# A change to a kernel

A Trainium2 kernel in raw Bass. Each change is traced through the code before it is run; then its result is given, and at the end why.

## The inputs

From the reference program:

~~~python
kernel_name = 'mk_gps_d2_gnn_r8_0c73e1'
~~~

The reference program's inputs, by name, type and shape:

~~~text
x: float32 [6250, 256]
src: int32 [200000]
dst: int32 [200000]
L0_gnn_W: float32 [256, 64]
L0_gnn_b: float32 [64]
L0_gnn_a_src: float32 [4, 64]
L0_gnn_a_dst: float32 [4, 64]
L0_mix_w_qkv: float32 [768, 256, 5]
L0_mix_bn_gamma: float32 [768]
L0_mix_bn_beta: float32 [768]
L0_mix_w_dw: float32 [768, 1, 5]
L0_mix_w_pw: float32 [768, 32, 1]
L0_mix_w_res: float32 [256, 512, 1]
L0_mix_b_res: float32 [256]
L0_ffn_Wg: float32 [256, 8]
L0_ffn_bg: float32 [8]
L0_ffn_bias: float32 [8]
L0_ffn_W1: float32 [8, 256, 512]
L0_ffn_b1: float32 [8, 512]
L0_ffn_W2: float32 [8, 512, 256]
L0_ffn_b2: float32 [8, 256]
L1_gnn_W: float32 [256, 256]
L1_gnn_attn_fc: float32 [4, 128]
L1_gnn_ln_gamma: float32 [256]
L1_gnn_ln_beta: float32 [256]
L1_gnn_ffn_w: float32 [256, 256]
L1_gnn_ffn_b: float32 [256]
L1_mix_Wqkv: float32 [256, 768]
L1_mix_Wproj: float32 [256, 256]
L1_mix_bproj: float32 [256]
L1_mix_ln_g: float32 [256]
L1_mix_ln_b: float32 [256]
L1_mix_Wg1: float32 [256, 64]
L1_mix_bg1: float32 [64]
L1_mix_Wg2: float32 [64, 256]
L1_mix_bg2: float32 [256]
L1_ffn_Wr: float32 [256, 8]
L1_ffn_br: float32 [8]
L1_ffn_W1: float32 [8, 256, 256]
L1_ffn_b1: float32 [8, 256]
L1_ffn_g1: float32 [8, 256]
L1_ffn_be1: float32 [8, 256]
L1_ffn_m1: float32 [8, 256]
L1_ffn_v1: float32 [8, 256]
L1_ffn_W2: float32 [8, 256, 256]
L1_ffn_b2: float32 [8, 256]
L1_ffn_g2: float32 [8, 256]
L1_ffn_be2: float32 [8, 256]
L1_ffn_m2: float32 [8, 256]
L1_ffn_v2: float32 [8, 256]
L1_ffn_Wo: float32 [8, 256, 256]
L1_ffn_bo: float32 [8, 256]
~~~

## The kernel

This version passes the check below. Parts that the changes do not touch are left out, as marked.

~~~python
import itertools
import math
import numpy as np
import concourse.bass as bass
from concourse import mybir
from contextlib import ExitStack, contextmanager
F32 = mybir.dt.float32
BF16 = mybir.dt.bfloat16
I32 = mybir.dt.int32
U32 = mybir.dt.uint32
ALU = mybir.AluOpType
ACT = mybir.ActivationFunctionType
AX = mybir.AxisListType
ds = bass.ds
P = 128
N = 6250
NT = -(-N // P)
LAST = N - (NT - 1) * P
# ... lines 19 to 21 left out
EJ = EC + 1
KT = 8
STEP_RING = 4
SPREAD_RING = 2
PAIR_STEPS = -(-EJ // KT)
# ... lines 27 to 36 stand in the diff
HALF2 = NTP // 2
AW = 260
BIG = 1.0e30
HEADROOM = 60.0
# ... lines 41 to 45 left out
class Chain:
# ... lines 47 to 57 left out
    def end(self):
        assert self.turn is None or self.n == self.per, (self.n, self.per)
# ... lines 60 to 83 left out
def stage_constants(nc, g, ctx):
    def sb(name, shape, dt=F32):
        return ctx.enter_context(nc.sbuf_tensor(name, shape, dt))
    g.iota_row = sb("iota_row", [P, P])
    g.lane = sb("lane", [P, 1])
    g.ident = sb("ident", [P, P])
    g.before = sb("before", [P, P])
# ... lines 91 to 94 left out
    with stage(nc) as own:
        made = own.enter_context(semaphore(nc, "iotas_made"))
        chain = own.enter_context(semaphore(nc, "const_chain"))
        with nc.Block() as block:
# ... lines 99 to 106 left out
            def _(dve):
                dve.wait_ge(made, 3)
                nc.vector.tensor_scalar(g.ident[:, :], g.iota_row[:, :], g.lane[:, :], None, ALU.is_equal)
                nc.vector.tensor_scalar(g.ident_h[:, :], g.iota_row[:, :], g.lane[:, :], None, ALU.is_equal)
                nc.vector.memset(g.never[:, :], -BIG)
                nc.vector.tensor_scalar(g.before[:, :], g.iota_row[:, :], g.lane[:, :], None, ALU.is_gt)
KEY_BASE = 0x40000000
COL_BITS = 13
# ... lines 115 to 120 stand in the diff
    M = 6
    PART = 10
    XS = 4
    SUMS, SQUARES, ROOT, LENGTH, LOG, FIRST, TILES_AT, LAST_SLOT = 0, 7, 14, 16, 18, 20, 22, 42
# ... lines 125 to 130 left out
    def enter(self, own):
# ... lines 132 to 144 left out
        self.ps_x = own.enter_context(nc.psum_tensor("ps_x0", [P, 512], F32))
        self.ps_r = own.enter_context(nc.psum_tensor("ps_r0", [P, 512], F32))
        self.ps_c = own.enter_context(nc.psum_tensor("ps_moment", [P, 2, 512], F32))
# ... lines 148 to 209 left out
    def scalar(self, act, s):
# ... lines 211 to 247 left out
        if self.TILES_AT <= s < self.LAST_SLOT:
            for i in self.tiles(s):
                if i + 1 < NTP:
                    norm(i + 1)
                if i < NTP:
                    act.wait_ge(self.turned, i + 1)
                    nc.scalar.copy(g.xt[:, :, i * P:(i + 1) * P], self.ps_x[:, 0:D].rearrange("p (c n) -> p c n", c=2)).then_inc(self.staged, 1)
# ... lines 255 to 257 left out
    def tensor(self, pe, s):
# ... lines 259 to 269 left out
        if self.TILES_AT <= s < self.LAST_SLOT:
            for i in self.tiles(s):
                if i < NTP:
# ... lines 273 to 275 left out
                    for c in range(2):
                        last = nc.tensor.transpose(self.ps_x[:, c * P:(c + 1) * P], self.xs[:, i % self.XS, c * P:(c + 1) * P], g.ident[:, :])
                    last.then_inc(self.turned, 1)
                if i >= 1:
# ... lines 280 to 288 left out
                    if t < NT:
                        rows = LAST if t == NT - 1 else P
# ... lines 291 to 293 left out
                        for c in range(2):
                            last = nc.tensor.matmul(self.ps_c[:, c, 0:D + 1], self.shifted[0:rows, t % 2, c * P:(c + 1) * P],
                                                    self.shifted[0:rows, t % 2, :], start=(t == 0), stop=(t == NT - 1))
                        last.then_inc(self.covered, 1)
    def vector(self, dve, s):
        nc, g = self.nc, self.g
        n, f, inv_f, q, lo, hi, small, scl, rstd = self.n, self.f, self.inv_f, self.q, self.lo, self.hi, self.small, self.scl, self.rstd
        if s == 2:
            dve.wait_ge(self.loaded, 80)
            nc.vector.tensor_copy(self.eye_a[:, 0:64], g.ident[0:64, 0:64]).then_inc(self.wide, 1)
# ... lines 304 to 347 left out
def stage_sort(nc, g, x, src, dst, guest):
# ... lines 349 to 366 left out
    with stage(nc) as own:
# ... lines 368 to 373 left out
        keys = [sb("keys_a", [P, SORTED]), sb("keys_b", [P, SORTED])]
        junk = sb("below_sign", [P, 2, 2 * PAIRS], BF16)
# ... lines 376 to 380 left out
        start_i = sb("start_i", [P, SINGLES], I32)
        odd_i = sb("odd_i", [P, SINGLES], I32)
        tile_of = sb("start_tile", [P, SINGLES])
        odd = sb("start_odd", [P, SINGLES])
        single_no = sb("single_no", [P, SINGLES])
        lane_of = sb("group_lane", [P, GROUPS])
        tile_hot = sb("tile_hot_s", [P, GROUPS, SINGLES])
        block_of = sb("block_of", [P, ENTRIES])
        end_col = sb("end_col", [NT, 1])
        own_pad = sb("own_pad_row", [P, 1])
        pair_no = sb("pair_no", [NT, PAIRS])
        past = junk[0:NT, 1, :].bitcast(F32)
        turned_keys = (dsts[:, 0:12 * P].bitcast(F32), junk[:, 0, 0:2 * P].bitcast(F32))
        ps = own.enter_context(nc.psum_tensor("ps_keys", [P, 4, 512], F32))
        rows_t = srcs[:, 0:GROUPS * P // 2].bitcast(BF16).rearrange("p (q n) -> p q n", n=P)
        list_turned, list_kept, list_out, listed = sem("list_turned"), sem("list_kept"), sem("list_out"), sem("listed")
        key_turned, key_kept, fetched, hot_made = sem("key_turned"), sem("key_kept"), sem("singles_fetched"), sem("start_hot_made")
        guest.enter(own)
        ps_a, ps_t, ps_b = guest.ps_r, guest.ps_x, guest.ps_c
# ... lines 400 to 406 left out
        at = [0, 0]
# ... lines 408 to 411 left out
        with nc.allow_non_contiguous_dma(reason="small columns"), nc.Block() as block:
            @block.sync
            def _(sp):
                sp.wait_ge(cleared, 2)
                sp.dma_start(srcs[:, 0:EC], src[0:EC * P].rearrange("(p j) -> p j", p=P)).then_inc(loaded, 16)
                sp.dma_start(dsts[:, 0:EC], dst[0:EC * P].rearrange("(p j) -> p j", p=P)).then_inc(loaded, 16)
                sp.dma_start(srcs[0:ER, EC:EJ], src[EC * P:E].rearrange("(p j) -> p j", j=1)).then_inc(loaded, 16)
# ... lines 419 to 430 stand in the diff
                nc.gpsimd.iota(edge_of[:, :], pattern=[[-P, NT]], base=1 - P, channel_multiplier=0,
                               allow_small_or_imprecise_dtypes=True).then_inc(iotas, 1)
                nc.gpsimd.iota(lane_i[:, :], pattern=[[0, 1]], base=0, channel_multiplier=1).then_inc(iotas, 1)
                nc.gpsimd.iota(single_no[:, :], pattern=[[1, SINGLES]], base=0, channel_multiplier=0,
# ... lines 435 to 437 left out
                nc.gpsimd.iota(pair_no[:, :], pattern=[[2 * P, PAIRS]], base=P - 1, channel_multiplier=0,
# ... lines 439 to 442 left out
            def _(act):
# ... lines 444 to 451 left out
                for n, (what, k, _) in enumerate(steps):
                    for h in range(2):
                        to = keys[now[h]]
                        for c, (g0, g1) in enumerate(CHUNKS[h]):
                            lo, hi = g0 * P, g1 * P
                            act.wait_ge(turned[h], 2 * n + c + 1)
                            of = ps[:, 2 * h + c, 0:hi - lo]
                            if what == "plain":
                                last = nc.scalar.copy(to[:, lo:hi], of)
                            elif k < 13:
                                v = to[:, lo:hi].rearrange("p (h f l) -> p h f l", f=4, l=1 << (k - 7))
                                u = of.rearrange("p (h f l) -> p h f l", f=4, l=1 << (k - 7))
                                nc.scalar.copy(v[:, :, 0:4:3, :], u[:, :, 0:4:3, :])
# ... lines 465 to 470 left out
                        now[h] = (now[h] + length + 1) % 2
                        guest.scalar(act, 2 * n + h)
                for c, (g0, g1) in enumerate(LISTS):
# ... lines 474 to 483 stand in the diff
                    pe.wait_ge(done[h], n + 1)
                    for c, (g0, g1) in enumerate(CHUNKS[h]):
                        for q in range(g0, g1):
                            last = nc.tensor.transpose(ps[:, 2 * h + c, (q - g0) * P:(q - g0 + 1) * P],
                                                       keys[of][:, q * P:(q + 1) * P], g.ident[:, :])
                        last.then_inc(turned[h], 1)
                now = [0, 0]
                for n, (what, k, _) in enumerate(steps):
                    for h in range(2):
# ... lines 493 to 498 left out
                        if n == 0 and h == 1:
                            pe.wait_ge(ends, 1)
                            nc.tensor.transpose(ps_t[0:NT, 0:P], cum[:, :], g.ident[:, :]).then_inc(ends_t, 1)
                        if n == 2 and h == 0:
                            pe.wait_ge(past_ready, 1)
                            for c in range(2):
                                last = nc.tensor.matmul(ps_b[:, c, 0:PAIRS // 2], g.ones[0:NT, :],
                                                        past[:, c * (PAIRS // 2):(c + 1) * (PAIRS // 2)], start=True, stop=True)
# ... lines 507 to 510 left out
                for h in range(2):
                    pe.wait_ge(done[h], len(steps) + 1)
                    for c in (2 * h, 2 * h + 1):
                        g0, g1 = LISTS[c]
                        for q in range(g0, g1):
                            last = nc.tensor.transpose(ps[:, c, (q - g0) * P:(q - g0 + 1) * P], keys[now[h]][:, q * P:(q + 1) * P], g.ident[:, :])
                        last.then_inc(key_turned, 1)
                    for c in (2 * h, 2 * h + 1):
                        pe.wait_ge(key_kept, c + 1)
                        for q in range(*LISTS[c]):
# ... lines 521 to 531 stand in the diff
                link = Chain(dve, chain)
                sgn = parity[:, 0:1]
                now = [0, 0]
                phase = [0, 0]
# ... lines 536 to 562 left out
                assert len(run_levels) % 2 == 0
                def run_level(h, i):
                    (lo, hi), (k, bit), (of, to) = SPANS[h], run_levels[i], (keys[i % 2], keys[1 - i % 2])
# ... lines 566 to 581 left out
                def merge(h, bits):
                    lo, hi = SPANS[h]
                    for bit in bits:
                        link(exchange(keys[now[h]], keys[1 - now[h]], lo, hi, bit))
# ... lines 586 to 592 left out
                def entry_blocks(s):
                    if s == 2:
                        dve.wait_ge(ends_t, 1)
                        link(nc.vector.tensor_copy(end_col[:, :], ps_t[0:NT, 0:1]))
# ... lines 597 to 603 stand in the diff
                def list_edges(lo, hi, key, part, down):
                    row, edge = part.bitcast(I32), key.bitcast(I32)
                    col, loc = g.col_idx[:, lo:hi], g.row_loc[:, lo:hi]
                    nc.vector.tensor_single_scalar(col, edge, (1 << COL_BITS) - 1, ALU.bitwise_and)
# ... lines 608 to 614 stand in the diff
                        link(nc.vector.tensor_tensor(two, two, down.unsqueeze(2).to_broadcast([P, (hi - lo) // 2, 2]), ALU.add))
                    link(nc.vector.scalar_tensor_tensor(part, loc, float(1 - P), loc, ALU.add, ALU.mult))
                    link(nc.vector.tensor_scalar(part, part, float(P), own_pad[:, 0:1], ALU.mult, ALU.min))
                    link(nc.vector.tensor_tensor(col, col, part, ALU.max))
# ... lines 619 to 621 left out
                def real_keys(lo, hi):
                    a, b = keys[0][:, lo:hi].bitcast(I32), keys[1][:, lo:hi].bitcast(I32)
                    link(nc.vector.tensor_scalar(a, srcs[:, lo:hi], COL_BITS, KEY_BASE, ALU.logical_shift_left, ALU.bitwise_or))
                    link(nc.vector.tensor_tensor(b, a, dsts[:, lo:hi], ALU.bitwise_or))
                def sign_keys(lo, hi):
                    link(nc.vector.tensor_scalar(keys[0][:, lo:hi], keys[1][:, lo:hi], sgn, None, ALU.mult))
# ... lines 628 to 636 left out
                link(nc.vector.memset(keys[1][:, EJ:SORTED].bitcast(I32), LAST_KEY))
# ... lines 638 to 640 left out
                link(nc.vector.tensor_scalar(cum[:, :], ps_a[:, 0:NT], -0.5, 0.5 * P * EJ, ALU.mult, ALU.add))
                dve.sem_inc(ends, 1)
                link(nc.vector.tensor_copy(start_i[:, :], cum[:, 0:SINGLES]))
                link(nc.vector.tensor_single_scalar(start_i[:, :], start_i[:, :], 7, ALU.logical_shift_right))
# ... lines 645 to 651 stand in the diff
                    if k == TOP:
                        ready(0)
                        ready(1)
                        of, to = keys[now[0]], keys[1 - now[0]]
# ... lines 656 to 668 left out
                        for h in range(2):
                            ready(h)
                            merge(h, reversed(range(7)))
# ... lines 672 to 683 stand in the diff
    ENDING = STEPS - (TURNS - 1) * STEP_RING
    VW = width - 4
    PARTS = 3
# ... lines 687 to 689 left out
    with stage(nc) as own:
# ... lines 691 to 694 left out
        got = sb("got", [P, STEP_RING, KT, width])
        st_idx = sb("st_idx", [P, STEP_RING, KT], I32)
        spread = sb("spread", [P, SPREAD_RING, KT * P], BF16)
        hot = sb("hot", [P, 2, KT, P])
        hot_t = sb("hot_t", [P, 2, KT, P], BF16)
        weighted = sb("weighted", [P, 2, KT, AW])
        z = sb("z", [P, KT, 4])
        z2 = sb("z2", [P, KT, 4])
        row_score = sb("row_score", [P, KT, SC])
# ... lines 704 to 708 left out
        weights = ps_w[:, 0:KT * 4].rearrange("p (k c) -> p k c", c=4)
        SP = PARTS * SC
        scores = ps_s[:, 0:KT * SP].rearrange("p (k a) -> p k a", a=SP)
        BEHIND = KT * SP
        count_to = ps_s[:, BEHIND:BEHIND + P]
        high, peak = (ps_s[:, BEHIND + P + k * KT * 4:BEHIND + P + (k + 1) * KT * 4].rearrange("p (k c) -> p k c", c=4) for k in range(2))
# ... lines 715 to 719 left out
        gathered = [sem(f"gathered{r}") for r in range(STEP_RING)]
        last_in = [sem(f"last_in{r}") for r in range(STEP_RING)]
        guest.enter(own)
        block = own.enter_context(nc.Block())
        def blocks_of(pair, count, engine):
            _, values = nc.values_load_multi_w_load_instructions(
                g.pair_block[0:1, ds(pair, count)], engines=(engine,), min_val=0, max_val=NT - 1,
                skip_runtime_bounds_check_because="stage_sort bounds every block number by NT - 1 before it is listed")
            return values
        def later(turn, r, by):
            return turn + (r + by) // STEP_RING, (r + by) % STEP_RING
        def exists(last, r, by):
            return not last or r + by < ENDING
# ... lines 733 to 743 stand in the diff
            return range(entries(i) // 2, entries(i))
        def all_turns(eng, one_turn):
            guest.phase = "first"
            one_turn(0, True, False)
            for lo, hi, guest.phase in guest.spans:
# ... lines 749 to 756 left out
        def _(pool):
            def gather(turn, r, first):
                j = turn * STEP_RING + r
                pool.wait_ge(idx_staged, j + 1)
                if not first:
                    pool.wait_ge(scaled, j - (STEP_RING - 1))
                if not first or r > 1:
                    t, q = (turn, r - 2) if r > 1 else (turn - 1, STEP_RING + r - 2)
                    pool.wait_ge(gathered[q], t * (16 * (KT - 1)) + 16 * (KT - 1))
                pool.nop(nofuse=True)
                for k in range(KT):
                    pool.indirect_dma_start(got[:, r, k, :], None, table,
                                            bass.IndirectOffsetOnAxis(ap=st_idx[:, r, k:k + 1], axis=0))\
                        .then_inc(gathered[r] if k < KT - 1 else last_in[r], 16)
            for r in range(STEP_RING):
                gather(0, r, True)
            assert (TURNS - 2) % AT_ONCE == 0
            with pool.Fori(0, (TURNS - 2) // AT_ONCE) as n:
                for k in range(AT_ONCE):
                    for r in range(STEP_RING):
# ... lines 777 to 780 left out
        def _(sp):
            def load(turn, r, first):
                i = turn * STEP_RING + r
                if not (first and r < SPREAD_RING):
                    sp.wait_ge(hot_t_ready, i - (SPREAD_RING - 1))
                sp.dma_start(spread[:, r % SPREAD_RING, :], row_list[ds(i, 1), :].to_broadcast([P, KT * P])).then_inc(spread_in[r % SPREAD_RING], 16)
# ... lines 787 to 792 left out
        def _(act):
            def stage_idx(turn, r):
                nc.scalar.copy(st_idx[:, r, :], g.col_idx[:, ds((turn * STEP_RING + r) * KT, KT)]).then_inc(idx_staged, 1)
            def weigh(turn, r, first):
                i = turn * STEP_RING + r
# ... lines 798 to 802 left out
            def one_turn(turn, first, last):
                for r in steps_of(last):
                    if not isinstance(turn, int) or (turn + 1) * STEP_RING + r < STEPS:
                        stage_idx(turn + 1, r)
                    if exists(last, r, 1):
                        t, q = later(turn, r, 1)
                        weigh(t, q, first and r + 1 < STEP_RING)
                    guest.scalar(act, turn, r)
            for r in range(STEP_RING):
# ... lines 812 to 815 left out
        def _(pe):
            def score(turn, r, first):
                i = turn * STEP_RING + r
# ... lines 819 to 822 left out
                for k in range(KT):
                    b = blocks[k * entries(i) // KT]
# ... lines 825 to 828 left out
            def sum_up(turn, r, first, half):
                i = turn * STEP_RING + r
# ... lines 831 to 833 left out
                for p in half:
                    if not (first and r == 0 and p < 2):
                        pe.wait_ge(added, first_entry(i) + (p - 1))
                    n = KT // entries(i)
# ... lines 838 to 841 left out
            def one_turn(turn, first, last):
                for r in steps_of(last):
                    sum_up(turn, r, first, low(turn * STEP_RING + r))
                    if exists(last, r, 2):
                        t, q = later(turn, r, 2)
                        score(t, q, first and r + 2 < STEP_RING)
                    guest.tensor(pe, turn, r)
                    sum_up(turn, r, first, high_of(turn * STEP_RING + r))
# ... lines 850 to 854 left out
        def _(dve):
            def one_hot(turn, r, first):
                i = turn * STEP_RING + r
                if not (first and r == 0):
                    dve.wait_ge(scored, i + 1)
                nc.vector.tensor_tensor(hot[:, r % 2, :, :], count_to.unsqueeze(1).to_broadcast([P, KT, P]),
                                        g.row_loc[:, ds(i * KT, KT)].unsqueeze(2).to_broadcast([P, KT, P]),
                                        ALU.is_equal).then_inc(hot_ready, 1)
            def one_hot_t(turn, r):
                i = turn * STEP_RING + r
                dve.wait_ge(spread_in[r % SPREAD_RING], (turn * (STEP_RING // SPREAD_RING) + r // SPREAD_RING) * 16 + 16)
                nc.vector.tensor_scalar(hot_t[:, r % 2, :, :].rearrange("p k n -> p (k n)"), spread[:, r % SPREAD_RING, :],
                                        g.lane[:, 0:1], None, ALU.is_equal).then_inc(hot_t_ready, 1)
            def exponents(turn, r):
                i = turn * STEP_RING + r
                link = Chain(dve, chain, 5 if TOPPED else 2, i)
                d = got[:, r, :, VW:width]
                dve.wait_ge(gathered[r], turn * (16 * (KT - 1)) + 16 * (KT - 1))
                dve.wait_ge(last_in[r], turn * 16 + 16)
                if isinstance(i, int) and i == 0:
# ... lines 875 to 888 left out
            def scale(turn, r):
                i = turn * STEP_RING + r
                dve.wait_ge(w_ready, i * 2 + 2)
                w = weights.unsqueeze(3).to_broadcast([P, KT, 4, 64])
                out = weighted[:, r % 2, :, 0:256].rearrange("p k (h d) -> p k h d", h=4)
                if shared:
                    v = got[:, r, :, 0:64].unsqueeze(2).to_broadcast([P, KT, 4, 64])
# ... lines 896 to 898 left out
            def add(turn, r, first, half, blocks):
                i = turn * STEP_RING + r
# ... lines 901 to 907 left out
            def one_turn(turn, first, last):
                for r in steps_of(last):
                    i = turn * STEP_RING + r
                    t, q = (turn, r - 1) if r else (turn - 1, STEP_RING - 1)
# ... lines 912 to 919 left out
                    if exists(last, r, 1):
                        one_hot(*later(turn, r, 1), first and r + 1 < STEP_RING)
# ... lines 922 to 969 left out
    _, passes = nc.values_load_multi_w_load_instructions(g.passes[0:1, 0:1], min_val=1, max_val=MOST_PASSES)
# ... lines 971 to 975 left out
def stage_l0_close(nc, g, of, table, mix):
# ... lines 977 to 979 left out
    with stage(nc) as own:
# ... lines 981 to 993 left out
        with nc.Block() as block:
# ... lines 995 to 1034 left out
            def _(dve):
# ... lines 1036 to 1052 left out
                rows = g.rows[:, :].rearrange("p (t c) -> p t c", c=8)
# ... lines 1054 to 1070 left out
class BallMix:
    TILES_ = NT
    spans = ((1, 2, "second"), (2, NT - 1, "tiles"), (NT - 1, NT, "tiles"), (NT, NT + 1, "drain"))
    M = 6
    CH = 3 * P
    def __init__(self, nc, g, mix):
        self.nc, self.g, self.mix = nc, g, mix
    def enter(self, own):
# ... lines 1079 to 1099 left out
        self.banks = own.enter_context(nc.psum_tensor("ps_mix", [P, 3, 512], F32))
# ... lines 1101 to 1171 left out
    def scalar(self, act, turn, r):
        nc, t = self.nc, turn
        def keep(j):
# ... lines 1175 to 1179 left out
            bank = self.banks[:, j % 3, 0:self.CH]
# ... lines 1181 to 1183 left out
            nc.scalar.copy(self.v[:, 4 * j:4 * j + 4, :], grp[:, :, 2, :]).then_inc(self.cat_kept, 1)
# ... lines 1185 to 1202 left out
        if r == 2 and self.has(t - 1):
# ... lines 1204 to 1211 left out
            nc.scalar.copy(self.ot[:, :], self.banks[:, 1, :]).then_inc(self.ot_ready, 1)
# ... lines 1213 to 1266 left out
WIDE_E = 512
# ... lines 1268 to 1275 left out
        self.of = w1, b1, w2, b2
# ... lines 1277 to 1281 left out
        to, of = ((self.w1s[:, e, 0:2 * WIDE_E].rearrange("p (c n) -> p c n", n=WIDE_E), w1[e].rearrange("(c p) n -> p c n", p=P)),
                  (self.w2s[:, e * 4:e * 4 + 4, :], w2[e].rearrange("(c p) n -> p c n", p=P)),
                  (self.w1s[:, e, 2 * WIDE_E:FIRST_E], b1[e].rearrange("(f p) -> p f", p=P)),
                  (self.b2s[:, e, :], b2[e:e + 1, :].to_broadcast([P, D])))[piece % 4]
        sp.dma_start(to, of).then_inc(self.weights_in, 16)
class TileOrder:
    def __init__(self, groups):
        ends = list(itertools.accumulate(groups))
        self.span = [(e - n, e) for n, e in zip(groups, ends)]
        self.of = [p for p, n in enumerate(groups) for _ in range(n)]
        at, self.second = -1, {}
        for j in range(len(self.of)):
            at = max(at + 1, self.span[self.of[j]][1] + 5)
# ... lines 1295 to 1318 left out
def stage_l0_out(nc, g, x, mix, acc, w, biases, comb, xn_rows):
# ... lines 1320 to 1323 left out
    with stage(nc) as own:
# ... lines 1325 to 1332 left out
        twice, apart, both, rstd, offset = (sb(name, [P, NT]) for name in ("mean_twice", "mean_apart", "squares", "rstd", "offset"))
# ... lines 1334 to 1343 left out
        with nc.Block() as block:
# ... lines 1345 to 1372 left out
            def _(act):
# ... lines 1374 to 1390 left out
                for i in range(NT + 1):
# ... lines 1392 to 1400 left out
                    if i >= 1:
# ... lines 1402 to 1405 left out
                        nc.scalar.copy(st[:, t % 2, :], ps_x[:, t % 2, 0:D]).then_inc(staged, 1)
# ... lines 1407 to 1488 left out
def stage_route(nc, g, comb, inputs):
    with stage(nc) as own:
# ... lines 1491 to 1498 left out
        at = sb("at8", [P, NTP])
# ... lines 1500 to 1521 left out
        ps_a = own.enter_context(nc.psum_tensor("ps_route_a", [P, 512], F32))
        ps_t = own.enter_context(nc.psum_tensor("ps_route_t", [P, 512], F32))
        ps_b = own.enter_context(nc.psum_tensor("ps_route_b", [P, 512], F32))
# ... lines 1525 to 1529 left out
        with nc.Block() as block:
# ... lines 1531 to 1546 left out
            def _(pe):
# ... lines 1548 to 1551 left out
                nc.tensor.transpose(ps_t[0:8, 0:P], end[:, :], g.ident[:, :]).then_inc(turned, 1)
                pe.wait_ge(past_made, 1)
                nc.tensor.matmul(ps_b[:, 0:SLOT_TILES], g.ones[0:8, :], past[:, :], start=True, stop=True).then_inc(tiles_of, 1)
# ... lines 1555 to 1633 left out
class TokenRows:
# ... lines 1635 to 1645 left out
    def load(self, sp, p):
# ... lines 1647 to 1650 left out
        for k in range(2):
            at = k * NPAD
            sp.dma_start(self.home(p, k)[:, 0:whole - a, :], self.y_rows[at + a * P:at + whole * P, :].rearrange("(t p) d -> p t d", p=P))\
                .then_inc(self.y_in[p % 2], 16)
            if b >= NT:
                sp.dma_start(self.home(p, k)[0:LAST, NT - 1 - a, :], self.y_rows[at + (NT - 1) * P:at + (NT - 1) * P + LAST, :]).then_inc(self.y_in[p % 2], 16)
# ... lines 1657 to 1677 left out
def stage_experts(nc, g, inputs, xn_rows, y_rows, after, tokens):
# ... lines 1679 to 1681 left out
    with stage(nc) as own:
# ... lines 1683 to 1718 left out
        with nc.Block() as block:
# ... lines 1720 to 1748 left out
            def _(pe):
# ... lines 1750 to 1757 left out
                def widen(turn, r, new, first):
# ... lines 1759 to 1763 left out
                    for f in range(4):
                        for c in range(2):
                            at = c * WIDE_E + f * P
# ... lines 1767 to 1783 left out
            def _(act):
                def keep_x(turn, r, new, first):
# ... lines 1786 to 1789 left out
                    nc.scalar.copy(xt[:, r % 2, :, :].rearrange("p c n -> p (c n)"), ps_x[:, r % 2, 0:D]).then_inc(x_kept, 1)
# ... lines 1791 to 1819 left out
class TableWeights:
    def __init__(self, nc, own, w, w_t, attn, gamma, beta, wg1, bg1, bias_row, row_of, spare):
        self.nc, self.of = nc, (w, w_t, attn, gamma, beta, wg1, bg1)
# ... lines 1823 to 1831 left out
        self.g1 = sb("g1raw", [P, 2, 64])
# ... lines 1833 to 1838 left out
    def load(self, sp):
        w, w_t, attn, gamma, beta, wg1, bg1 = self.of
        with self.nc.allow_non_contiguous_dma(reason="columns of weights"):
            sp.dma_start(self.wl[:, :, 0:D], w.rearrange("(c p) n -> p c n", p=P)).then_inc(self.loaded, 16)
            sp.dma_start(self.wt[:, :, :], w_t.rearrange("(c p) n -> p c n", p=P)).then_inc(self.loaded, 16)
            sp.dma_start(self.g1[:, :, :], wg1.rearrange("(c p) n -> p c n", p=P)).then_inc(self.loaded, 16)
# ... lines 1845 to 1853 left out
            for h in range(4):
                at = 64 * (h % 2)
                sp.dma_start(self.a[at:at + 64, h // 2, h:h + 1], attn[h:h + 1, 64:128].rearrange("o d -> d o")).then_inc(self.loaded, 16)
                sp.dma_start(self.a[at:at + 64, h // 2, 4 + h:5 + h], attn[h:h + 1, 0:64].rearrange("o d -> d o")).then_inc(self.loaded, 16)
GROUPS_E = (2, 5, 7, 7, 7, 7, 7, 5, 3)
def stage_l1_enter(nc, g, weights, tokens, table, hg, mix, w_qkv):
# ... lines 1860 to 1867 left out
    with stage(nc) as own:
# ... lines 1869 to 1877 left out
        twice, apart, both, sd, ratio = (sb(name, [P, NTP]) for name in ("mean_twice", "mean_apart", "squares", "sd", "ratio"))
# ... lines 1879 to 1899 left out
        with nc.allow_non_contiguous_dma(reason="columns of weights"), nc.Block() as block:
# ... lines 1901 to 1931 left out
            def _(act):
# ... lines 1933 to 1942 left out
                for i in range(NTP + 2):
# ... lines 1944 to 1953 left out
                    if 1 <= i <= NTP:
                        t = i - 1
                        act.wait_ge(turned, t + 1)
                        nc.scalar.copy(g.xt[:, :, t * P:(t + 1) * P], ps_x[:, t % 2, 0:D].rearrange("p (c n) -> p c n", c=2)).then_inc(staged, 1)
                    if i >= 2:
# ... lines 1959 to 1963 left out
                        nc.scalar.copy(row[:, t % ROWS, :], ps_r[:, t % 2, 0:W]).then_inc(row_ready, 1)
# ... lines 1965 to 1967 left out
            def _(pe):
# ... lines 1969 to 1976 left out
                for c in range(2):
                    last = nc.tensor.matmul(ps_r[:, 1, 0:64], bet_w[:, c, :], weights.g1[:, c, :], start=(c == 0), stop=(c == 1))
                last.then_inc(b_made, 1)
                for i in range(NTP + 6):
                    if i < NTP:
# ... lines 1982 to 1984 left out
                        for c in range(2):
                            last = nc.tensor.transpose(ps_x[:, i % 2, c * P:(c + 1) * P], xs[:, i % XS, c * P:(c + 1) * P], g.ident[:, :])
# ... lines 1987 to 2008 left out
                for m in range(2):
                    last = nc.tensor.matmul(ps_x[:, 0, m * P:(m + 1) * P], kwide[:, m, :], g.ident[:, :], start=True, stop=True)
                last.then_inc(k_spread, 1)
            @block.vector
            def _(dve):
# ... lines 2014 to 2039 left out
                for c in range(2):
                    nc.vector.tensor_copy(bet_w[:, c, :], weights.bet[:, c:c + 1].to_broadcast([P, P])).then_inc(wide, 1)
                    nc.vector.tensor_scalar(wl[:, c, 264:328], weights.g1[:, c, :], weights.gam[:, c:c + 1], None, ALU.mult)
# ... lines 2043 to 2086 left out
                rows = g.rows[:, :].rearrange("p (t c) -> p t c", c=8)
                link(nc.vector.tensor_copy(rows[:, :, 0:4], score[:, :, 4:8]))
# ... lines 2089 to 2091 left out
                link(nc.vector.tensor_tensor(rows[:, :, 4:8], rows[:, :, 0:4],
                                             allmax[:, 0:4].unsqueeze(1).to_broadcast([P, NTP, 4]), ALU.add))
                link(nc.vector.scalar_tensor_tensor(rows[:, :, 4:8], rows[:, :, 4:8], 0.2, rows[:, :, 4:8], ALU.mult, ALU.max))
                link(nc.vector.tensor_scalar(rows[:, :, 4:8], rows[:, :, 4:8], -HEADROOM, None, ALU.add))
# ... lines 2096 to 2099 left out
        self.nc, self.of, self.b = nc, (gamma, beta, w, w_r, b_r), b
# ... lines 2101 to 2107 left out
            sp.dma_start(self.bet[:, :], beta.rearrange("(c p) -> p c", p=P)).then_inc(landed, 16)
            sp.dma_start(self.wl8[:, :, :], w_r.rearrange("(c p) n -> p c n", p=P)).then_inc(landed, 16)
            sp.dma_start(self.bias8[:, :], b_r.rearrange("(o n) -> o n", o=1).to_broadcast([P, 8])).then_inc(landed, 16)
class GateMix:
# ... lines 2112 to 2118 stand in the diff
        self.nc, self.g, self.mix = nc, g, mix
    def enter(self, own):
        nc = self.nc
        def sb(name, shape, dt=F32):
# ... lines 2123 to 2136 left out
        self.banks = own.enter_context(nc.psum_tensor("ps_gate_mix", [P, 4, 512], F32))
# ... lines 2138 to 2149 left out
    def keys_tile(self, turn, r):
        if self.phase not in ("first", "keys", "last keys") or (self.phase == "last keys" and r >= 2):
            return None
        return turn * 2 + r // 2
    def out_tile(self, turn, r, behind=0):
        if self.phase not in ("first out", "out", "last"):
            return None
        j = (turn - self.OUT_AT) * 2 + r // 2 - behind
        if isinstance(j, int) and not 0 <= j < NT:
            return None
        return j
    def later_than(self, j, n):
        return not isinstance(j, int) or j >= n
    def load(self, sp, turn, r):
# ... lines 2164 to 2168 left out
        if self.phase == "first out" and r == 0 and turn == self.OUT_AT:
# ... lines 2170 to 2201 left out
    def tensor(self, pe, turn, r):
        nc, mix, bank, h = self.nc, self.mix, self.banks, r // 2
        i = self.keys_tile(turn, r)
        if i is not None and r % 2 == 0:
# ... lines 2206 to 2210 left out
            for c in range(2):
                nc.tensor.matmul(bank[:, 0, :], self.xin[:, h, c, :], mix.wkv[:, c, :], start=(c == 0), stop=False)
            nc.tensor.matmul(bank[:, 0, 0:D], self.g.ones[0:1, :], mix.small[0:1, :], start=False, stop=True).then_inc(self.kv_made, 1)
        if i is not None and r % 2 == 1:
            pe.wait_ge(self.kv_kept, i + 1)
            n = LAST if self.phase == "last keys" else P
            first = self.phase == "first" and r == 1
            for m in range(2):
                last = nc.tensor.matmul(bank[:, 1 + m, 0:P + 1], self.ke[0:n, m * P:(m + 1) * P], self.vv[0:n, m, :],
                                        start=first, stop=self.phase == "last keys")
            last.then_inc(self.used, 1)
        if self.phase == "last keys" and r == 2:
            pe.wait_ge(self.cx_ready, 2)
            for c in range(2):
                for m in range(2):
                    nc.tensor.matmul(bank[:, 0, c * D + m * P:c * D + (m + 1) * P], mix.wqt[:, m, c * P:(c + 1) * P], self.cx[:, m, :],
                                     start=True, stop=True).then_inc(self.wqc_made, 1)
        j, b = self.out_tile(turn, r), self.out_tile(turn, r, 1)
        if b is not None and r % 2 == 0:
            pe.wait_ge(self.og_ready, b + 1)
            pe.wait_ge(self.ht_ready, b + 1)
            for c in range(2):
                last = nc.tensor.transpose(bank[:, 2, P + c * P:P + (c + 1) * P], self.og[:, c, 0:P], self.g.ident[:, :])
            last.then_inc(self.og_turned, 1)
        if j is not None and r % 2 == 0:
# ... lines 2236 to 2238 left out
            nc.tensor.transpose(bank[:, 2, 0:P], self.hin[:, h, :], self.g.ident[:, :]).then_inc(self.ht_made, 1)
# ... lines 2240 to 2242 left out
            for c in range(2):
                last = nc.tensor.matmul(bank[:, 0, 0:D], self.xin[:, h, c, :], mix.wkv[:, c, 0:D], start=(c == 0), stop=(c == 1))
            last.then_inc(self.out_made, 1)
        if j is not None and r % 2 == 1:
# ... lines 2247 to 2251 left out
            nc.tensor.matmul(bank[:, 1, 0:D], self.ht[:, :], mix.small[:, :], start=True, stop=True).then_inc(self.gate_made, 1)
        if b is not None and r % 2 == 1:
# ... lines 2254 to 2256 left out
            for c in range(2):
                nc.tensor.matmul(bank[:, 3, 0:D], self.ogt[:, c, :], mix.wqt[:, c, :], start=(c == 0), stop=False)
            nc.tensor.matmul(bank[:, 3, 0:D], self.g.ones[0:1, :], mix.bias_row[:, :], start=False, stop=True).then_inc(self.proj, 1)
    def scalar(self, act, turn, r):
        nc, bank = self.nc, self.banks
        i = self.keys_tile(turn, r)
        if i is not None and r % 2 == 0:
# ... lines 2264 to 2268 left out
            nc.scalar.activation(self.ke[:, :], bank[:, 0, 0:D], ACT.Exp)
            nc.scalar.copy(self.vv[:, :, 0:P], bank[:, 0, D:2 * D].rearrange("p (m n) -> p m n", m=2)).then_inc(self.kv_kept, 1)
        j, b = self.out_tile(turn, r), self.out_tile(turn, r, 1)
        if j is not None and r % 2 == 0:
# ... lines 2273 to 2275 left out
            nc.scalar.copy(self.ht[0:64, :], bank[0:64, 2, 0:P]).then_inc(self.ht_ready, 1)
        if b is not None and r % 2 == 0:
# ... lines 2278 to 2280 left out
            nc.scalar.copy(self.ogt[:, :, :], bank[:, 2, P:3 * P].rearrange("p (c n) -> p c n", c=2)).then_inc(self.ogt_ready, 1)
        if j is not None and r % 2 == 1:
# ... lines 2283 to 2285 left out
            nc.scalar.activation(self.gate[:, :], bank[:, 1, 0:D], ACT.Sigmoid).then_inc(self.gate_ready, 1)
    def vector_first(self, dve, turn, r):
        nc, mix, bank = self.nc, self.mix, self.banks
        if self.phase == "last keys" and r == 2:
            dve.wait_ge(self.used, NT)
            nc.vector.reciprocal(self.rk[:, :], bank[:, 1:3, P]).then_inc(self.rk_ready, 1)
            dve.wait_ge(self.rk_ready, 1)
            for m in range(2):
                nc.vector.scalar_tensor_tensor(self.cx[:, m, :], bank[:, 1 + m, 0:P], self.rk[:, m:m + 1], mix.mask[:, :],
                                               ALU.mult, ALU.mult).then_inc(self.cx_ready, 1)
        if self.phase == "first out" and turn == self.OUT_AT and r == 0:
            dve.wait_ge(self.wqc_made, 4)
            nc.vector.tensor_copy(mix.wkv[:, :, 0:D], bank[:, 0, :].rearrange("p (c n) -> p c n", c=2)).then_inc(self.wqc_ready, 1)
# ... lines 2299 to 2307 left out
        if b is not None and r % 2 == 0:
            dve.wait_ge(self.proj, b + 1)
            if self.later_than(b, 2):
                dve.wait_ge(self.stored[r // 2], (turn - self.OUT_AT - 1) * 16)
# ... lines 2312 to 2316 left out
def stage_l1_tail(nc, g, acc, top, table, x_t, weights, comb, side):
# ... lines 2318 to 2320 left out
    with stage(nc) as own:
# ... lines 2322 to 2333 left out
        twice, apart, both = ([sb(f"{name}_{k}", [P, NT]) for k in range(2)] for name in ("mean_twice", "mean_apart", "squares"))
# ... lines 2335 to 2338 left out
        rows = g.rows[:, :].rearrange("p (t c) -> p t c", c=8)
# ... lines 2340 to 2350 left out
        with nc.allow_non_contiguous_dma(reason="columns of weights"), nc.Block() as block:
# ... lines 2352 to 2394 left out
            def _(act):
# ... lines 2396 to 2408 left out
                for i in range(order.ticks):
# ... lines 2410 to 2416 left out
                    if 1 <= i <= NT:
# ... lines 2418 to 2421 left out
                        nc.scalar.copy(st[:, t % 2, :, :].rearrange("p c n -> p (c n)"), ps_x[:, t % 2, 0:D]).then_inc(staged, 1)
# ... lines 2423 to 2425 left out
                    if i - 1 in order.second:
                        j = order.second[i - 1]
                        act.wait_ge(turned2, j + 1)
                        nc.scalar.copy(a3[:, j, 0:D], ps_x2[:, j % 2, 0:D]).then_inc(staged2, 1)
# ... lines 2430 to 2572 left out
def stage_ffn(nc, g, turned, comb, inputs, out):
    EPS = 0.001
    CUT = 4
    HALVES = ((0, CUT * P), (CUT * P, (SUP - CUT) * P))
    ws, par_in, bo, w_in, p_in, b_in = inputs.ws, inputs.par_in, inputs.bias, inputs.w_in, inputs.p_in, inputs.b_in
    with stage(nc) as own:
# ... lines 2579 to 2611 left out
        with nc.Block() as block:
# ... lines 2613 to 2626 left out
            def _(pe):
                def second_layer(q, par):
                    for f in range(2):
                        for hf in range(2):
                            j = f * 2 + hf
                            for c in range(2):
                                at, n = HALVES[hf]
# ... lines 2634 to 2717 left out
            def _(act):
# ... lines 2719 to 2727 left out
                def step(pair, par, s, first):
                    q = (pair * 2 + par) * SUPS + s
                    act.wait_ge(p_made, q * 7 + 1)
                    nc.scalar.copy(first_p[:, :], ps_h[:, 0, 0:half]).then_inc(p_kept, 1)
# ... lines 2732 to 2736 left out
                    for f in range(2):
                        for hf in range(2):
                            j = f * 2 + hf
                            act.wait_ge(h_made, q * 4 + (j + 1))
                            at, n = HALVES[hf]
                            relu(h2, 1, par, f, h2[:, f, at:at + n], ps_h[:, j, 0:n])
                def own_columns(pair, par):
                    e = pair * 2 + par
                    nc.scalar.copy(own_s[:, par, 0, :, :], scale[:, :, ds(e * 2, 2)]).then_inc(o_own, 1)
                    nc.scalar.copy(own_s[:, par, 1, :, :], shift[:, :, ds(e * 2, 2)]).then_inc(o_own, 1)
# ... lines 2747 to 2829 left out
def build_all(nc, A, out):
# ... lines 2831 to 2837 left out
    with ExitStack() as ctx:
# ... lines 2839 to 2841 left out
        g.rows = ctx.enter_context(nc.sbuf_tensor("rows", [P, NTP * 8], F32))
# ... lines 2843 to 2845 left out
        g.row_loc = ctx.enter_context(nc.sbuf_tensor("row_loc", [P, TILES], F32))
# ... lines 2847 to 2929 left out
~~~

## The check

Each version is built for the chip and then run in the instruction-level simulator with its race detector on. The run must end, and the outputs must be finite and agree with the reference within bounds. A version can fail by a data race, a semaphore race, a deadlock, NaN or inf, wrong values, a read of memory that it has not written, or a refusal by the build. The simulator fills memory that was never written with NaN and refuses most reads of bytes that still belong to an earlier tile.

## Change 1, to the kernel above

~~~diff
--- before.py
+++ after.py
@@ -27,10 +27,11 @@
 PAIRS = PAIR_STEPS * KT // 2
 SINGLES = NT - 1
 STEPS = PAIR_STEPS + SINGLES // KT
-ENTRIES = PAIRS + SINGLES
+ENTRIES = SINGLES + PAIRS
+SINGLE_STEPS = SINGLES // KT
 TILES = STEPS * KT
 SORTED = -(-EJ // P) * P
-assert SINGLES % KT == 0 and PAIR_STEPS % STEP_RING == 0
+assert SINGLES % KT == 0 and PAIR_STEPS % STEP_RING == 0 and SINGLE_STEPS <= 2 * STEP_RING
 D = 256
 NTP = NT + NT % 2
 NPAD = NTP * P
@@ -115,6 +116,7 @@
 LAST_KEY = KEY_BASE | ((64 * P - 1) << COL_BITS)
 GROUPS = SORTED // P
 LISTS = ((0, 4), (4, 8), (8, 12), (12, 13))
+ROW_LISTS = ((1, 4, 0), (4, 8, 1), (8, 12, 2), (12, 13, 3), (0, 1, 0))
 LOW_G = 8
 assert SORTED - P < TILES <= SORTED and N <= 64 * P and NPAD <= 1 << COL_BITS
 class BallTable:
@@ -419,12 +421,12 @@
                 sp.dma_start(dsts[0:ER, EC:EJ], dst[EC * P:E].rearrange("(p j) -> p j", j=1)).then_inc(loaded, 16)
                 guest.load(sp, x)
                 guest.spill(sp)
-                for c, (g0, g1) in enumerate(LISTS):
+                for c, (g0, g1, _) in enumerate(ROW_LISTS):
                     sp.wait_ge(list_kept, c + 1)
                     rows = min(P, TILES - g0 * P)
                     sp.dma_start(g.row_list.rearrange("i (k n) -> (i k) n", n=P)[g0 * P:min(g1 * P, TILES), :].rearrange("(q p) n -> p q n", p=rows),
                                  rows_t[0:rows, g0:g1, :]).then_inc(list_out, 16)
-                sp.wait_ge(list_out, 16 * len(LISTS))
+                sp.wait_ge(list_out, 16 * len(ROW_LISTS))
                 guest.arrived(sp)
             @block.gpsimd
             def _(pool):
@@ -474,10 +476,11 @@
                     act.wait_ge(key_turned, c + 1)
                     to = turned_keys[0][:, g0 * P:g1 * P] if g1 <= 12 else turned_keys[1]
                     nc.scalar.copy(to, ps[:, c, 0:(g1 - g0) * P]).then_inc(key_kept, 1)
-                for c, (g0, g1) in enumerate(LISTS):
+                for c, (g0, g1, bank) in enumerate(ROW_LISTS):
                     rows = min(P, TILES - g0 * P)
                     act.wait_ge(list_turned, c + 1)
-                    nc.scalar.copy(rows_t[0:rows, g0:g1, :], ps[0:rows, c, 0:(g1 - g0) * P].rearrange("p (q n) -> p q n", n=P)).then_inc(list_kept, 1)
+                    at = g0 % 4 * P
+                    nc.scalar.copy(rows_t[0:rows, g0:g1, :], ps[0:rows, bank, at:at + (g1 - g0) * P].rearrange("p (q n) -> p q n", n=P)).then_inc(list_kept, 1)
             @block.tensor
             def _(pe):
                 def turn(h, n, of):
@@ -521,11 +524,13 @@
                             of = turned_keys[0][:, q * P:(q + 1) * P] if q < 12 else turned_keys[1]
                             last = nc.tensor.matmul(ps_t[:, 0:SINGLES], of, tile_hot[:, q, :], start=(q == 0), stop=(q == GROUPS - 1))
                 last.then_inc(fetched, 1)
-                for c, (g0, g1) in enumerate(LISTS):
-                    pe.wait_ge(listed, 1 if g1 * P <= 2 * PAIRS else 2)
+                for g0, g1, bank in ROW_LISTS:
+                    pe.wait_ge(listed, 2 if g0 * P < SINGLES else 1)
+                    if g0 * P < SINGLES:
+                        pe.wait_ge(list_kept, 1)
                     for q in range(g0, g1):
                         n = min(P, TILES - q * P)
-                        last = nc.tensor.transpose(ps[0:n, c, (q - g0) * P:(q - g0 + 1) * P], g.row_loc[:, q * P:q * P + n], g.ident[:, :])
+                        last = nc.tensor.transpose(ps[0:n, bank, q % 4 * P:(q % 4 + 1) * P], g.row_loc[:, q * P:q * P + n], g.ident[:, :])
                     last.then_inc(list_turned, 1)
             @block.vector
             def _(dve):
@@ -597,7 +602,7 @@
                         nc.vector.tensor_scalar(past[:, :], pair_no[:, :], end_col[:, 0:1], None, ALU.is_ge).then_inc(past_ready, 1)
                     if s == 6:
                         dve.wait_ge(blocks_of, 1)
-                        link(nc.vector.tensor_scalar(block_of[:, 0:PAIRS].rearrange("p (c n) -> p c n", c=2), ps_b[:, :, 0:PAIRS // 2],
+                        link(nc.vector.tensor_scalar(block_of[:, SINGLES:ENTRIES].rearrange("p (c n) -> p c n", c=2), ps_b[:, :, 0:PAIRS // 2],
                                                      float(NT - 1), None, ALU.min))
                         link(nc.vector.tensor_copy(g.pair_block[:, :], block_of[0:1, :]))
                         link(nc.vector.tensor_scalar(block_of[:, :], block_of[:, :], float(-P), None, ALU.mult))
@@ -608,7 +613,7 @@
                     link(nc.vector.tensor_scalar(row, edge, COL_BITS, 64 * P - 1, ALU.logical_shift_right, ALU.bitwise_and))
                     link(nc.vector.tensor_copy(loc, row))
                     if down is None:
-                        down = block_of[:, PAIRS:ENTRIES]
+                        down = block_of[:, 0:SINGLES]
                         link(nc.vector.tensor_tensor(loc, loc, down, ALU.add))
                     else:
                         two = loc.rearrange("p (n two) -> p n two", two=2)
@@ -645,7 +650,7 @@
                 nc.vector.tensor_copy(tile_of[:, :], start_i[:, :])
                 link(nc.vector.tensor_single_scalar(odd_i[:, :], start_i[:, :], 1, ALU.bitwise_and))
                 link(nc.vector.tensor_copy(odd[:, :], odd_i[:, :]))
-                link(nc.vector.tensor_tensor(block_of[:, PAIRS:ENTRIES], single_no[:, :], odd[:, :], ALU.add))
+                link(nc.vector.tensor_tensor(block_of[:, 0:SINGLES], single_no[:, :], odd[:, :], ALU.add))
                 nc.vector.tensor_tensor(tile_hot[:, :, :], tile_of[:, :].unsqueeze(1).to_broadcast([P, GROUPS, SINGLES]),
                                         lane_of[:, :].unsqueeze(2).to_broadcast([P, GROUPS, SINGLES]), ALU.is_equal).then_inc(hot_made, 1)
                 for k in range(8, TOP + 1):
@@ -672,12 +677,12 @@
                 assert now[0] == now[1] and 2 * len(steps) == guest.LAST_SLOT
                 link(nc.vector.tensor_scalar(own_pad[:, :], g.lane[:, :], float(NT * P), None, ALU.add))
                 of, other = keys[now[0]], keys[1 - now[0]]
-                list_edges(0, 2 * PAIRS, of[:, 0:2 * PAIRS], other[:, 0:2 * PAIRS], block_of[:, 0:PAIRS])
+                list_edges(SINGLES, TILES, of[:, 0:2 * PAIRS], other[:, 0:2 * PAIRS], block_of[:, SINGLES:ENTRIES])
                 dve.sem_inc(listed, 1)
                 guest.moments(dve)
                 dve.wait_ge(fetched, 1)
                 link(nc.vector.tensor_copy(of[:, 2 * PAIRS:TILES], ps_t[:, 0:SINGLES]))
-                list_edges(2 * PAIRS, TILES, of[:, 2 * PAIRS:TILES], other[:, 2 * PAIRS:TILES], None)
+                list_edges(0, SINGLES, of[:, 2 * PAIRS:TILES], other[:, 2 * PAIRS:TILES], None)
                 dve.sem_inc(listed, 1)
 def stage_aggregate(nc, g, tag, table, width, shared, rows, row_list, acc, top, guest):
     TURNS = -(-STEPS // STEP_RING)
@@ -733,11 +738,11 @@
         def steps_of(last):
             return range(ENDING if last else STEP_RING)
         def entries(i):
-            return KT // 2 if not isinstance(i, int) or i < PAIR_STEPS else KT
+            return KT // 2 if not isinstance(i, int) or i >= SINGLE_STEPS else KT
         def first_entry(i):
-            if not isinstance(i, int) or i < PAIR_STEPS:
-                return i * (KT // 2)
-            return PAIRS + (i - PAIR_STEPS) * KT
+            if not isinstance(i, int) or i >= SINGLE_STEPS:
+                return i * (KT // 2) + SINGLE_STEPS * (KT // 2)
+            return i * KT
         def low(i):
             return range(entries(i) // 2)
         def high_of(i):
@@ -2112,7 +2117,7 @@
     KV_TURNS = NTP // 2
     OUT_AT = KV_TURNS
     END = 2 * KV_TURNS
-    spans = ((1, OUT_AT - 1, "keys"), (OUT_AT - 1, OUT_AT, "last keys"),
+    spans = ((1, 2, "keys"), (2, OUT_AT - 1, "keys"), (OUT_AT - 1, OUT_AT, "last keys"),
              (OUT_AT, OUT_AT + 1, "first out"), (OUT_AT + 1, OUT_AT + 2, "first out"), (OUT_AT + 2, END - 2, "out"),
              (END - 2, END - 1, "out"), (END - 1, END, "out"))
     def __init__(self, nc, g, mix):
~~~

### Trace

1. The hunks, in order.
- Constants: `ENTRIES` keeps its value; `SINGLE_STEPS = SINGLES // KT` is new, with an assert against `2 * STEP_RING`.
- `ROW_LISTS`: five (g0, g1, bank) entries, group 0 last.
- Sync: five DMAs `rows_t` to `g.row_list`; `list_kept` waits 1..5, `list_out` wait 80.
- Scalar: five copies out of `ps` at column `g0 % 4 * P`; `list_turned`, `list_kept`.
- Tensor: transposes of `g.row_loc` into `ps[:, bank, q % 4 * P ...]`; `listed` waits change; a new `list_kept` wait.
- Vector: pair blocks move to `block_of[:, SINGLES:ENTRIES]`, single blocks to `block_of[:, 0:SINGLES]`.
- Vector: `list_edges` writes pairs to columns `SINGLES:TILES` of `g.col_idx` and `g.row_loc`, singles to `0:SINGLES`.
- Aggregate: `entries` and `first_entry` put single steps first.
- `GateMix.spans`: turn 1 is split off.

2. Numbers. `NT` = 49, `SINGLES` = 48, `SINGLE_STEPS` = 6, and 6 <= 8 holds. `LISTS` ends at 13 groups, so `SORTED` = 1664 and `TILES` lies in 1537..1664. `TILES` = 2·`PAIRS` + 48. The line for `EC` is left out. `PAIR_STEPS` is a multiple of 4, and `EJ` > 1536 with 8·`PAIR_STEPS` >= `EJ` gives at least 196; 8·`PAIR_STEPS` + 48 <= 1664 gives at most 200. `GateMix.END` = 50 gives `TURNS` = 51, so `STEPS` is 201..204 and `PAIR_STEPS` = 196: `STEPS` = 202, `TILES` = 1616, `PAIRS` = 784, `ENDING` = 2. `BallMix.spans` also ends at `NT + 1` = 50.

3. `listed` against the transposes. The first increment follows the writes of `row_loc[:, 48:1616]`, the second those of `row_loc[:, 0:48]`. Entries (1,4), (4,8), (8,12), (12,13) have g0·128 >= 48, wait for 1 and read columns 128..1615: all in the first call. Entry (0,1) reads 0..127, covering both calls, and waits for 2. Are the writes complete at `dve.sem_inc(listed, 1)`? The last write to `loc` is `link(...)`; the body of `link` is left out, while its use `link(...)` followed by `sem_inc` is unchanged. The tensor engine now reads `loc` columns 128 and up while the second call writes columns 0..47 only: disjoint bytes.

4. PSUM bank 0 is used twice. Entry 0 writes columns 128..511 (q = 1, 2, 3), entry 4 writes 0..127. The Trainium skill, PSUM — Partial Sum Buffer, says two engines on one bank and quadrant collide even at disjoint columns. Can the scalar copy of entry 0 overlap the transpose of group 0? `pe.wait_ge(list_kept, 1)` stands before that transpose, and the first `list_kept` increment is attached to entry 0's copy; the same page gives the scalar queue as strict FIFO and attached increments as firing on completion. Entry 4's copy waits `list_turned` >= 5. Earlier readers of banks 0..3 are the `key_kept` copies, for which the tensor engine has already waited `key_kept` 1..4. The bank is guarded at both ends.

5. Shapes of the copies and DMAs. Entry 0: `at` = 128, read 128:512, three groups into `rows_t[:, 1:4, :]`. Entries 1, 2: `at` = 0, 0:512. Entry 3: `rows` = 1616 − 1536 = 80, bank 3, 0:128, transpose with n = 80 at column 0. Entry 4: `at` = 0, 0:128. Each read matches what was written. DMA rows are 128:512, 512:1024, 1024:1536, 1536:1616 and 0:128, which cover 0..1615 once; five increments of 16 meet the wait for 80. No cycle: `listed` 2 needs `fetched`, raised before this loop; `list_kept` 1 needs `list_turned` 1, raised by entry 0. `rows_t` aliases `srcs`, whose printed readers (`real_keys`) precede `listed` 1, so earlier copies into it harm nothing printed.

6. `block_of`. Singles are written at `block_of[:, 0:SINGLES]` before the merge loop; at s == 6 the pairs go to 48:832, 784 columns viewed as 2 × 392 to match `ps_b[:, :, 0:PAIRS // 2]`. Then all 832 columns are copied to `g.pair_block` and scaled by −128. `list_edges(48, 1616, ...)` takes 1568 columns of keys, and `down` broadcasts [P, 784, 2]: shapes agree. The second call takes 48 columns with `block_of[:, 0:48]`. The list in `g.pair_block` now reads 48 singles, then 784 pairs, the same order as the tiles.

7. `entries` and `first_entry`. i = 0: 8 entries from 0. i = 5: 8 from 40, ending at 47. i = 6: 24 + 24 = 48, 4 entries, tiles 48..55, pairs 0..3. i = 100: 424. i = 201: 804 + 24 = 828, ending at 831 = `ENTRIES` − 1. The numbering has no gap, so `pe.wait_ge(added, first_entry(i) + (p - 1))` counts consistently: at i = 0, p = 2 it waits for 1; at i = 6, p = 0 for 47, the add of entry 46, two entries behind.

8. Is any single step reached with a register index? Single steps lie in turn 0 (i 0..3) and turn 1 (i 4, 5). A register `turn` always gets 4 entries. `one_turn(0, ...)` is static. Turn 1 is the span (1, 2) in `BallMix` already and in `GateMix` after the split. Whether a span of length one is unrolled is decided in lines 749 to 756, left out; printed code such as `turn == self.OUT_AT` inside "first out", which is split into length-one spans, relies on integer turns there. From turn 2 on, the look-back `(turn - 1, STEP_RING - 1)` reaches i = 7 at the earliest, a pair step, and look-ahead only goes higher. The prologue and turn 0's look-ahead to i = 4, 5 are static. The tail turns hold pair steps, for which both branches agree.

9. `GateMix` after the split. Turn 1 keeps phase "keys" with an integer turn: `keys_tile` gives 2, 2, 3, 3, and `first` is false, so the accumulation in banks 1 and 2 continues with `start=False`. `later_than(j, n)` now compares real numbers for tiles 2, 3; its thresholds in the key phase are left out, and the printed one is 2. The loop span is 2..24, 22 turns in place of 23; any unroll condition on it is left out. The pool's gather loop, the `spread` loads and `stage_idx` index by step only and do not depend on the kind of step.

10. Order of accumulation. Singles are now added into `acc` before the pairs. The add and any running maximum are in lines left out; the printed shift uses `allmax` and `HEADROOM`, independent of step order. In turn 0 the waits skipped are `first and r == 0 and p < 2`, which fit two slots whether the step has 4 or 8 entries; 8-entry steps existed before. The number of block registers live in turn 0 and 1 rises to 8 a step, as in the former tail.

11. Weighing. No printed line gives a race, an unmet wait, a mismatch of shape or an unwritten read. The riskiest new access is the transpose of group 0 into bank 0 after the scalar copy of groups 1..3, closed by `pe.wait_ge(list_kept, 1)`. What remains open lies in omitted lines, among them the first-turn handling in `add` and the span driver. The version is expected to pass.

Verdict before the run: it passes the check (chance of passing: 77 in 100).

### Result

The version passed the check. It also gave the right result on a Trainium2 chip.

## Why change 1 passed

A near version failed with a data race:

~~~text
PsumBankConflict: PSUM bank conflict (core 0): PE WRITE(ps_keys) and the earlier Activation READ(ps_keys) both use PSUM bank 0, partitions 0-31, and nothing orders them: the earlier instruction is Activation instruction #438 and engine PE is only synchronized with Activation instructions through #437.
Prior Instruction I-1194 : ACT TensorCopy wait:S[list_turned]>=1 out=[dt.bfloat16@srcs_set+128:[[3126, 128], [1, 384]]] in=[dt.float32@ps_keys_set+128:[[2048, 128], [1, 384]]]  update:S[list_kept]++1
[cut]
~~~

From that version to this one:

~~~diff
--- before.py
+++ after.py
@@ -527,4 +527,6 @@
                 for g0, g1, bank in ROW_LISTS:
                     pe.wait_ge(listed, 2 if g0 * P < SINGLES else 1)
+                    if g0 * P < SINGLES:
+                        pe.wait_ge(list_kept, 1)
                     for q in range(g0, g1):
                         n = min(P, TILES - q * P)
~~~

The risk is bank 0 of `ps`, which `ROW_LISTS` uses twice. Entry (1, 4, 0) is transposed into columns 128..511 and copied out by the scalar engine. Entry (0, 1, 0) is transposed last, into columns 0..127 of the same bank. The columns are disjoint, but the Trainium skill, PSUM — Partial Sum Buffer, states that two engines on one bank and quadrant collide even at disjoint columns.

`pe.wait_ge(list_kept, 1)` keeps them apart: the first `list_kept` increment is attached to the copy of entry (1, 4, 0), and the page says an attached increment fires on completion.

The near version lacks that wait. Its message names that copy: I-1194, waiting on `list_turned` >= 1, reading `ps_keys` from element 128 for 384 columns and raising `list_kept` by 1. The PE write is not printed; by the code it is the transpose of group 0, the only write to bank 0 of `ps` after the first `list_turned` increment and the only one that the added wait precedes. Its remaining wait, `pe.wait_ge(listed, 2)`, is met by the vector engine, which had not waited for `list_kept`, and so does not cover that copy; PE was synchronized with the scalar engine only through #437, one short of #438.

The kernel before the change needed no such wait: each `LISTS` entry had its own bank `c`, transposed into once in this loop.

The trace in hindsight. Step 4 decided it: it found bank 0 used twice and closed it with `pe.wait_ge(list_kept, 1)`, the wait whose absence fails the near version. Step 2 inferred `PAIR_STEPS` = 196 from `GateMix.END` with `EC` left out. Steps 3, 8, 9 and 10 rested on left-out lines: the body of `link`, the span driver, the key-phase thresholds and `add`. The simulator pass settles those doubts for its checks: the order behind `listed`, steps 4 and 5 of turn 1 handled as single steps, the 22-turn loop and singles added before pairs. The chip run gave right values too.

To carry over. When a change makes two transposed groups share a PSUM bank, even at disjoint columns, with a ScalarE copy of the earlier group between them, check that the later TensorE write is ordered after that copy, for instance by a wait on the semaphore that the copy increments. A wait on the producer of the input does not order those two when, as here, nothing orders the producer after that copy.
